# A change to a kernel

A Trainium2 kernel in raw Bass. Each change is traced through the code before it is run; then its result is given, and at the end why.

## The inputs

The reference program's inputs, by name, type and shape:

~~~text
L0_attn_x: float32 [16, 256, 128]
L0_attn_A_log: float32 [128, 16]
L0_attn_D_param: float32 [128]
L0_attn_W_bc: float32 [128, 32]
L0_attn_W_dt: float32 [128, 64]
L0_attn_W_dtproj: float32 [64, 128]
L0_attn_b_dtproj: float32 [128]
L0_ffn_gate_w: float32 [8, 128]
L0_ffn_w1: float32 [8, 128, 512]
L0_ffn_b1: float32 [8, 512]
L0_ffn_w2: float32 [8, 512, 128]
L0_ffn_b2: float32 [8, 128]
L1_attn_W_Q: float32 [128, 128]
L1_attn_W_K: float32 [128, 128]
L1_attn_W_V: float32 [128, 128]
L1_ffn_gamma: float32 [128]
L1_ffn_beta: float32 [128]
L1_ffn_Wg: float32 [8, 128]
L1_ffn_bg: float32 [8]
L1_ffn_W1: float32 [8, 512, 128]
L1_ffn_b1: float32 [8, 512]
L1_ffn_W2: float32 [8, 128, 512]
L1_ffn_b2: float32 [8, 128]
~~~

## The kernel

This version passes the check below. Parts that the changes do not touch are left out, as marked.

~~~python
from contextlib import ExitStack
import concourse.bass as bass
from concourse import mybir
ALU = mybir.AluOpType
ACT = mybir.ActivationFunctionType
AX_X = mybir.AxisListType.X
F32, F16, BF16 = mybir.dt.float32, mybir.dt.float16, mybir.dt.bfloat16
I32, U32 = mybir.dt.int32, mybir.dt.uint32
P = 128
SEQ, SLEN, D = 16, 256, 128
NTOK = SEQ * SLEN
TILES = NTOK // P
GROUPS = 8
TG = TILES // GROUPS
GC = TG * P
NS = 16
RANK = 64
NE = 8
HID = 512
HC = HID // P
HEADS, HD = 16, 8
# ... lines 22 to 32 stand in the diff
XR = 8
RR = 4
AHEAD = 6
PAIRS = 2 * TILES
# ... lines 37 to 43 stand in the diff
    def done(self, ins):
# ... lines 45 to 48 left out
    def seq(self, ins):
        self.done(ins)
        self.wait()
def build(nc, a, out):
    ctx = ExitStack()
    with ctx:
        def sb(name, shape, dt=F32):
            return ctx.enter_context(nc.sbuf_tensor(name, shape, dt))
        def ps(name, shape, dt=F32):
            return ctx.enter_context(nc.psum_tensor(name, shape, dt))
        def sem(name):
# ... lines 60 to 91 stand in the diff
        cols = sb("cols", [P, 2 + NS])
        avec = sb("avec", [P, NS])
# ... lines 94 to 104 left out
        topw = sb("topw", [P, 2, TILES])
        pair_of = sb("pair_of", [P, BLOCKS], I32)
# ... lines 107 to 122 stand in the diff
        s_sent = [sem(f"s_sent{i}") for i in range(RR)]
# ... lines 124 to 131 left out
        s_whi, s_wlo = sem("s_whi"), sem("s_wlo")
        s_var, s_rstd = sem("s_var"), sem("s_rstd")
        s_xn = sem("s_xn")
        s_xnT = sem("s_xnT")
        s_xT = sem("s_xT")
        s_lg = sem("s_lg")
        s_bc, s_parts = sem("s_bc"), sem("s_parts")
        s_low, s_lowout = sem("s_low"), sem("s_lowout")
        s_pre = sem("s_pre")
# ... lines 141 to 153 stand in the diff
        s_prod = sem("s_prod")
        s_ysum = sem("s_ysum")
# ... lines 156 to 163 stand in the diff
        s_norm = sem("s_norm")
        s_xf, s_gb = sem("s_xf"), sem("s_gb")
        s_xg = sem("s_xg")
        s_qkv, s_v = sem("s_qkv"), sem("s_v")
        s_qks, s_qke = sem("s_qks"), sem("s_qke")
        s_tran = sem("s_tran")
# ... lines 170 to 194 stand in the diff
        xn = work_all.rearrange("p (t c) -> p t c", c=D)
        x_all = x[:, :, :].rearrange("p t c -> p (t c)")
        xf = big[:, :].rearrange("p (t c) -> p t c", t=TILES)
# ... lines 198 to 204 stand in the diff
            return bass.ds(g * GC + t * P, P)
        def col(i):
            return bass.ds(i, 1)
        def ticks_of(l, g):
            return range(sum(TICKS[l][:g]), sum(TICKS[l][:g + 1]))
# ... lines 210 to 220 stand in the diff
            for i in range(CHUNK):
# ... lines 222 to 224 left out
            return ins
# ... lines 226 to 233 stand in the diff
                if b not in values:
# ... lines 235 to 238 left out
        def _(e):
            part = TILES // XIN
            for i in range(XIN):
# ... lines 242 to 248 stand in the diff
                      (b1[:, 0:NE * HC], a["b1_0"]), (b1[:, NE * HC:2 * NE * HC], a["b1_1"]),
                      (bgate[:, :], a["bg"].to_broadcast([P, NE]))]
# ... lines 251 to 272 stand in the diff
                        e.dma_start(dst, src).then_inc(s_late, 16)
# ... lines 274 to 281 left out
        @block.gpsimd
# ... lines 283 to 298 stand in the diff
            for q in range(3):
# ... lines 300 to 326 stand in the diff
                        e.wait_ge(s_inv, l * CHUNKS + c - 1)
                    highs(e, c).then_inc(s_high1, 1)
                e.wait_ge(s_rout, 16 * GROUPS * (l + 1))
                e.wait_ge(s_idx, l + 1)
# ... lines 331 to 341 stand in the diff
                for b in range(AHEAD):
# ... lines 343 to 346 left out
                    send(b)
# ... lines 348 to 355 stand in the diff
                e.wait_ge(s_var, n)
# ... lines 357 to 360 left out
                e.activation(logits_all, logits_all, ACT.Exp).then_inc(s_expout, 1)
# ... lines 362 to 386 stand in the diff
                        st.done(e.activation(logs(k), logs(k), ACT.Exp, scale=-1.0))
                    st.wait()
# ... lines 389 to 403 stand in the diff
                softplus(g)
                weights_high(2 * g + 1)
            gate_exp(1)
            def table_for(function):
                st.seq(e.activation(table[:, :], avec[0:1, 0:1], function))
            def decay_of(g, n):
# ... lines 410 to 442 stand in the diff
            e.wait_ge(s_avec, 1)
# ... lines 444 to 451 stand in the diff
                    ins = e.activation(work_all[:, tile(g, t)], x_all[:, tile(g, t)], ACT.Identity,
                                       bias=ntmp[:, col(g * TG + t)], scale=rstd[:, col(g * TG + t)])
                ins.then_inc(s_xn, 1)
# ... lines 455 to 457 left out
            for pair in range(0, GROUPS // 2 - 1):
                for par in range(2):
                    g = pair * 2 + par
                    e.wait_ge(s_xnT, g + (GROUPS + 1))
                    e.copy(xT[:, group(g)], turned(par)).then_inc(s_xT, 1)
                    normalise(g + 2)
            for g in range(GROUPS - 2, GROUPS):
                e.wait_ge(s_xnT, g + (GROUPS + 1))
                e.copy(xT[:, group(g)], turned(g % 2)).then_inc(s_xT, 1)
            rstd_of(3)
# ... lines 468 to 474 stand in the diff
            gate_exp(2)
            def head_input(g):
                e.wait_ge(s_qkv, g + 1)
                e.copy(xTg, xT[:, group(g)]).then_inc(s_xg, 1)
            def v_out(g):
                e.wait_ge(s_qkv, g + 2)
                e.copy(work[:, 2, :].rearrange("p (t c) -> p t c", t=TG), pb[:, :, 2 * D:3 * D]).then_inc(s_v, 1)
            def head_exps(g):
                for k in range(2):
                    e.wait_ge(s_qks, g * 2 + (k + 2))
                    e.activation(work[:, k, :], work[:, k, :], ACT.Exp).then_inc(s_qke, 1)
# ... lines 486 to 495 left out
            expert = experts_of(e)
# ... lines 497 to 500 left out
            for g in range(0, GROUPS):
                e.wait_ge(s_x1, g + (GROUPS + BACK + 1))
                e.dma_start(out[bass.ds(g * GC, GC), :].rearrange("(t p) d -> p t d", p=P),
                            x[:, bass.ds(g * TG, TG), :]).then_inc(s_out, 16)
            e.wait_ge(s_out, 16 * GROUPS)
# ... lines 506 to 512 stand in the diff
                for t in range(TG):
                    ins = e.transpose(dst[:, t * P:(t + 1) * P], src[:, tile(g, t)], idf[:, :])
                ins.then_inc(s_xnT, 1)
            def gate_logits(l, g, src):
                for t in range(TG):
                    at = (g * TG + t) * NE
# ... lines 519 to 521 left out
            def ranks(l):
                e.wait_ge(s_mask, l + 1)
                e.matmul(pb[:, 0, 0:TILES * NE], upper[:, :], mask[:, :], start=True, stop=True)
                e.matmul(pb[:, 1, 0:TILES * NE], ones[:, :], mask[:, :], start=True, stop=True).then_inc(s_rank, 1)
            e.wait_ge(s_xn, 1)
            to_channels(work_all, 0)
            for g in range(GROUPS):
                e.wait_ge(s_xT, g + 1)
                if g > 0:
                    e.wait_ge(s_lowout, g)
# ... lines 532 to 538 stand in the diff
                    to_channels(work_all, g + 1)
# ... lines 540 to 583 stand in the diff
                ins.then_inc(s_l1, 1)
# ... lines 585 to 606 stand in the diff
                for i in range(CHUNK):
                    e.matmul(po[:, 0:BLOCKS], low_one[:, c % 2, i, :], high_one[:, c % 2, i, :],
# ... lines 609 to 612 left out
            def to_tokens(g):
                e.wait_ge(s_yT, g + 1)
                for t in range(TG):
# ... lines 616 to 624 stand in the diff
                        b_row(g + 1, n + 2 - NS)
                    for c in range(CHUNKS):
# ... lines 627 to 635 stand in the diff
                        to_tokens(g - 1)
                y_sum(g, NS - 2)
                y_sum(g, NS - 1)
                if g == GROUPS - 1:
                    for tick in range(BLOCKS, BLOCKS + DRAIN):
                        blocks_tick(0, tick, expert)
                    to_tokens(g)
            expert = experts_of(e)
# ... lines 644 to 647 left out
            for g in range(GROUPS):
                e.wait_ge(s_xn, g + (GROUPS + 1))
# ... lines 650 to 678 left out
            def head_group(g, expert):
                for i, tick in enumerate(ticks_of(1, g)):
# ... lines 681 to 683 left out
                    for quarter in {7: (0, 1), 8: (2, 3)}.get(i, ()):
# ... lines 685 to 691 stand in the diff
            for tick in range(BLOCKS, BLOCKS + DRAIN):
                blocks_tick(1, tick, expert)
        @block.vector
        def _(e):
# ... lines 696 to 703 stand in the diff
                    ins = e.bn_stats(stats[:, bass.ds(g * TG + t, 1), :].rearrange("p a c -> p (a c)"),
                                     src[:, tile(g, t)])
                return ins
            def moments(n):
# ... lines 708 to 714 left out
                e.scalar_tensor_tensor(out=vare[:, :], in0=ntmp[:, :], scalar=0.25, in1=vare[:, :],
                                       op0=ALU.mult, op1=ALU.add).then_inc(s_var, 1)
# ... lines 717 to 748 left out
            def route(l):
# ... lines 750 to 756 left out
                two, first, second, spare = tk(place(64)), tk(place(256)), tk(place(256)), tk(place(256))
                totals, upto, dest = tk(place(256)), tk(place(256)), tk(place(256))
                over, per, ends, base = (place(n) for n in (NE * TILES, NE, NE, NE))
# ... lines 760 to 818 left out
            def combine(l, turn_, q):
                g = turn_ * BACK + q
                e.wait_ge(s_back[q], turn_ * 32 + (32 + l * (32 * GROUPS // BACK)))
                for k in range(2):
                    for t in range(TG):
                        at = x_all[:, tile(g, t)]
# ... lines 825 to 842 left out
            e.tensor_scalar(avec[:, :], avec[:, :], -1.0, None, ALU.mult).then_inc(s_avec, 1)
# ... lines 844 to 851 stand in the diff
                st.seq(e.tensor_tensor(hid[64:96, 0, :], hid[64:96, 0, :], parts[64:96, group(g)], ALU.subtract))
# ... lines 853 to 859 stand in the diff
                e.tensor_tensor(big[:, group(g)], big[:, group(g)], log, ALU.add).then_inc(s_delta, 1)
                st.seq(e.engine_nop())
            AHEAD = 2
            for g in range(AHEAD):
                normalise(work_all, x_all, g).then_inc(s_xn, 1)
            scan_input(0)
            above_zero(0)
            for pair in range(0, GROUPS // 2 - 1):
                g = pair * 2
                normalise(work_all, x_all, g + 2).then_inc(s_xn, 1)
                scan_input(g + 1)
                above_zero(g + 1)
                normalise(work_all, x_all, g + 3).then_inc(s_xn, 1)
# ... lines 873 to 877 left out
# ... lines 878 to 911 stand in the diff
                if n >= 2:
                    e.wait_ge(s_scan, g * NS + (n - 1 + NS))
                e.tensor_tensor(work[:, n % 2, :], dx, pb[:, n % 2, :], ALU.mult).then_inc(s_bx, 1)
            def scan(g, n):
                e.wait_ge(s_a, g * NS + (n + 1))
                e.wait_ge(s_bx, g * NS + (n + 1))
                if n >= 2:
                    e.wait_ge(s_prod, g * NS + (n - 1))
                for h in range(GC // SLEN):
                    sl = slice(h * SLEN, (h + 1) * SLEN)
                    ins = e.tensor_tensor_scan(work[:, 2 + n % 2, sl], decay[:, n, sl], work[:, n % 2, sl],
# ... lines 923 to 942 stand in the diff
                    scan(g, n)
                    for c in range(CHUNKS):
                        if inverted_at(c) == g * NS + n + 1:
# ... lines 946 to 954 stand in the diff
                        end_scan(g - 1)
                weigh(g, NS - 1)
# ... lines 957 to 963 stand in the diff
                        blocks_tick(0, tick)
                    end_scan(g)
# ... lines 966 to 982 left out
            def experts_input(g, step):
                for t in range(TG):
                    at, i = tile(g, t), col(g * TG + t)
# ... lines 986 to 993 left out
            for g in range(0, GROUPS - 1):
                experts_input(g + 1, 0).then_inc(s_xf, 1)
                e.wait_ge(s_xf, g + 1)
                experts_input(g, 1).then_inc(s_gb, 1)
            e.wait_ge(s_xf, GROUPS)
            experts_input(GROUPS - 1, 1).then_inc(s_gb, 1)
            e.wait_ge(s_lg, 2 * GROUPS)
            st.seq(e.tensor_tensor(logits[:, :, :], po[:, 0:TILES * NE].rearrange("p (t k) -> p t k", t=TILES),
                                   bgate[:, :].unsqueeze(1).to_broadcast([P, TILES, NE]), ALU.add))
# ... lines 1003 to 1009 stand in the diff
            def head_softmax(g, i):
                psq = pb[:, :, 0:D].rearrange("p t (h d) -> p t h d", d=HD)
                psk = pb[:, :, D:2 * D].rearrange("p t (h d) -> p t d h", d=HD)
                if i == 4:
                    e.wait_ge(s_v, g + 2)
                    e.tensor_reduce(qmax.rearrange("p (t h) -> p t h", t=TG), psq, AX_X, ALU.max)
                    st.seq(e.tensor_reduce(kmax.rearrange("p (t d) -> p t d", t=TG), psk, AX_X, ALU.max))
                    e.tensor_tensor(q_.rearrange("p (t h d) -> p t h d", t=TG, d=HD), psq,
                                    qmax.rearrange("p (t h) -> p t h", t=TG).unsqueeze(3).to_broadcast(
                                        [P, TG, HEADS, HD]), ALU.subtract).then_inc(s_qks, 1)
                    e.tensor_tensor(k_.rearrange("p (t h d) -> p t h d", t=TG, d=HD),
                                    pb[:, :, D:2 * D].rearrange("p t (h d) -> p t h d", d=HD),
                                    kmax.rearrange("p (t d) -> p t d", t=TG).unsqueeze(2).to_broadcast(
                                        [P, TG, HEADS, HD]), ALU.subtract).then_inc(s_qks, 1)
# ... lines 1024 to 1105 left out
~~~

## The check

Each version is built for the chip and then run in the instruction-level simulator with its race detector on. The run must end, and the outputs must be finite and agree with the reference within bounds. A version can fail by a data race, a semaphore race, a deadlock, NaN or inf, wrong values, a read of memory that it has not written, or a refusal by the build. The simulator fills memory that was never written with NaN and refuses most reads of bytes that still belong to an earlier tile. The race detector takes semaphore waits and drains, with what follows from them, as order. Queue order serves between TensorE's matmuls and transposes, except in the row-tile case below; on another engine it does not order a compute instruction's write after an earlier compute instruction's read, whatever the distance. It also counts as data races, when nothing orders them, two engines on one PSUM bank and 32-partition quadrant, reads included; two matmuls from different row tiles of one tiling mode into one bank and quadrant; and two Pool instructions in which different Q7 cores both read or both write the same 16 partitions, the cores being counted from each operand's start partition. A wait on an engine's compute instruction covers its earlier compute instructions. Most reads of SBUF or PSUM bytes last written under another tensor's name are refused, padding included.

## Change 1, to the kernel above

~~~diff
--- before.py
+++ after.py
@@ -22,11 +22,12 @@
 LN_EPS = 1e-5
 TOP_EPS = (1e-9, 1e-8)
 BLOCKS = 72
-TICKS = ((0, 9, 10, 10, 10, 11, 11, 11), (9,) * GROUPS)
+TICKS = ((0, 7, 10, 11, 11, 11, 11, 11), (9,) * GROUPS)
 LATE = 6
+WINDOW = 4
+CR = 4
 BPG = 9
-ROWF = 2 * D
-DRAIN = 5
+DRAIN = 6
 BACK = 4
 HR = 3
 XIN = 4
@@ -37,7 +38,7 @@
 CHUNK = 8
 CHUNKS = PAIRS // CHUNK
 POOL_HIGH = (1, 4, 6)
-assert BLOCKS >= 2 * TILES + NE - 1 and all(sum(t) == BLOCKS for t in TICKS) and BLOCKS % XR == 0 and BLOCKS % RR == 0
+assert BLOCKS >= 2 * TILES + NE - 1 and all(sum(t) == BLOCKS for t in TICKS) and BLOCKS % XR == 0 and XR % 2 == 0 and BLOCKS % RR == 0
 class Steps:
     def __init__(self, eng, sem):
         self.eng, self.sem, self.n = eng, sem, 0
@@ -60,32 +61,33 @@
             return ctx.enter_context(nc.semaphore(name))
         def dram(name, shape, dt):
             return nc.dram_tensor(name, shape, dt, kind="Internal").ap()
-        rows_dram = [dram(f"rows{l}", [NTOK, ROWF], F16) for l in range(2)]
+        rows_dram = [dram(f"rows{l}", [NTOK, D], F32) for l in range(2)]
         NRES = 2 * NTOK
+        c_dram = dram("c_rows", [NS, NTOK], F32)
         res_dram = [dram(f"results{l}", [NRES, D], F32) for l in range(2)]
         x = sb("x", [P, TILES, D])
         xT = sb("xT", [P, NTOK])
         big = sb("big", [P, NTOK])
         parts = sb("parts", [P, NTOK], BF16)
-        rows = sb("rows", [P, TILES, ROWF], F16)
         decay = sb("decay", [P, NS, GC])
+        c_ring = sb("c_ring", [P, CR, GC])
         work = sb("work", [P, 8, GC])
         w1h = sb("w1h", [P, 2 * NE * HID], F16)
         w1l = sb("w1l", [P, 2 * NE * HID], F16)
-        w2 = sb("w2", [P, 2 * NE, HC, 2, D], F16)
-        xrow = sb("xrow", [P, XR, ROWF], F16)
-        xrT = sb("xrT", [P, 2, 2 * D], F16)
+        w2 = sb("w2", [P, 2 * NE * HID])
+        b2 = sb("b2", [1, NE * D])
+        xrow = sb("xrow", [P, XR, D])
+        xrT = sb("xrT", [P, 2, 2, 2 * D], F16)
         arena = sb("arena", [P, 9 * HID // 2])
         res = sb("res", [P, RR, D])
         b1 = sb("b1", [P, 2 * NE * HC])
         idf = sb("idf", [P, P])
-        idh = sb("idh", [P, P], F16)
         table = sb("table", [1, 1])
-        ones_h = sb("ones_h", [1, P], F16)
+        ones_f = sb("ones_f", [1, P])
         upper = sb("upper", [P, P], BF16)
         ones = sb("ones", [P, P], BF16)
         pick = sb("pick", [96, 2 * NS], BF16)
-        wbc = sb("wbc", [P, 96])
+        wbc = sb("wbc", [P, P])
         wdt = sb("wdt", [P, RANK])
         wdp = sb("wdp", [RANK, D])
         gate = sb("gate", [P, 2, NE])
@@ -107,16 +109,15 @@
         row_of = sb("row_of", [P, BLOCKS], I32)
         eid = sb("eid", [1, BLOCKS], I32)
         pb = ps("pb", [P, 4, GC])
-        py = ps("py", [P, GC])
-        px = ps("px", [P, 2 * D], F16)
-        ph = ps("ph", [P, HID])
+        ph = ps("ph", [P, 2, HID])
         po = ps("po", [P, GC])
+        pz = ps("pz", [P, GC])
         s_x = [sem(f"s_xin{i}") for i in range(XIN)]
         s_small = sem("s_small")
         s_late = sem("s_late")
-        s_b2p = sem("s_b2p")
-        s_b2 = sem("s_b2")
-        s_stage = [sem(f"s_stage{i}") for i in range(8)]
+        s_b2 = [sem(f"s_b2_{i}") for i in range(2)]
+        s_w = [sem(f"s_w{i}") for i in range(2)]
+        s_stage = [sem(f"s_stage{i}") for i in range(NE)]
         s_rout = sem("s_rout")
         s_low1, s_high1, s_inv, s_idx = sem("s_low1"), sem("s_high1"), sem("s_inv"), sem("s_idx")
         s_row = [sem(f"s_row{i}") for i in range(XR)]
@@ -141,13 +142,14 @@
         s_abs, s_relu = sem("s_abs"), sem("s_relu")
         s_soft = sem("s_soft")
         s_delta = sem("s_delta")
-        s_rhi = sem("s_rhi")
-        s_rlo = sem("s_rlo")
         s_mask, s_rank = sem("s_mask"), sem("s_rank")
         s_expin, s_expout = sem("s_expin"), sem("s_expout")
         s_topw = sem("s_topw")
         s_slot = sem("s_slot")
-        s_bb, s_cb = sem("s_bb"), sem("s_cb")
+        s_bb = sem("s_bb")
+        s_cT = sem("s_cT")
+        s_cst = [sem(f"s_cst{i}") for i in range(2)]
+        s_c = [sem(f"s_c{i}") for i in range(CR)]
         s_bx = sem("s_bx")
         s_a = sem("s_a")
         s_scan = sem("s_scan")
@@ -156,8 +158,8 @@
         s_yT, s_yTT = sem("s_yT"), sem("s_yTT")
         s_att = sem("s_att")
         s_xr, s_xrout = sem("s_xr"), sem("s_xrout")
-        s_l1, s_gelu, s_hl = sem("s_l1"), sem("s_gelu"), sem("s_hl")
-        s_hh = sem("s_hh")
+        s_xl = sem("s_xl")
+        s_l1, s_gelu = sem("s_l1"), sem("s_gelu")
         s_l2, s_res = sem("s_l2"), sem("s_res")
         s_x1 = sem("s_x1")
         s_add = sem("s_add")
@@ -170,25 +172,17 @@
         s_p1, s_tsum = sem("s_p1"), sem("s_tsum")
         block = ctx.enter_context(nc.Block())
         decay_all = decay[:, :, :].rearrange("p a c -> p (a c)")
-        stage = decay_all.rearrange("p (s c) -> p s c", s=8)
         count_i, row_i = arena[:, 0:P].bitcast(I32), arena[:, P:P + 1].bitcast(I32)
         at_f = mask[:, :].bitcast(F32).rearrange("p (k q) -> p k q", k=2)
         empty = stats[:, :, :].rearrange("p t c -> p (t c)")[:, 0:BLOCKS]
-        hid = arena[:, 0:2 * HID].rearrange("p (r c) -> p r c", r=2)
-        hid_h = arena[:, 2 * HID:7 * HID // 2].bitcast(F16).rearrange("p (r c) -> p r c", r=HR)
-        hid_l = arena[:, 7 * HID // 2:9 * HID // 2].bitcast(F16).rearrange("p (r c) -> p r c", r=2)
+        hid = arena[:, 0:HR * HID].rearrange("p (r c) -> p r c", r=HR)
         low_one = arena[:, 0:CHUNK * P].bitcast(BF16).rearrange("p (r i c) -> p r i c", r=2, c=P)
         high_one, high_row = (arena[:, 2 * HID + k * CHUNK * BLOCKS:2 * HID + (k + 1) * CHUNK * BLOCKS].bitcast(BF16)
                               .rearrange("p (r i c) -> p r i c", r=2, c=BLOCKS) for k in range(2))
-        w2_all = w2[:, :, :, :, :].rearrange("p n c k d -> p (n c k d)")
-        rows_all = rows[:, :, :].rearrange("p t c -> p (t c)")
-        b2 = rows_all.bitcast(F32)[0:1, 0:NE * D]
-        b2_parts = rows_all[0:1, 2 * NE * D:4 * NE * D]
         parts_f = parts[:, :].bitcast(F32)
         wqkv = parts_f[:, 0:3 * D]
         gb = parts_f[:, 3 * D:5 * D].rearrange("p (k d) -> p k d", k=2)
-        tmp_a = hid_h[:, 0:2, :].rearrange("p r c -> p (r c)").bitcast(F32)
-        tmp_b = hid_l[:, :, :].rearrange("p r c -> p (r c)").bitcast(F32)
+        tmp_a, tmp_b = hid[:, 1, :], hid[:, 2, :]
         yT = work[:, 7, :]
         xTg = work[:, 6, :]
         work_all = work[:, :, :].rearrange("p a c -> p (a c)")
@@ -198,7 +192,9 @@
         logits_all = logits[:, :, :].rearrange("p t k -> p (t k)")
         low = res[:, :, :].rearrange("p r c -> p (r c)")[0:RANK, 0:GC]
         product = decay_all.rearrange("p (k t c) -> p k t c", k=2, t=TG)
-        SMALL = 13
+        py = pb[:, 2, :]
+        c_stage = xrow[:, :, :].rearrange("p r c -> p (r c)").rearrange("p (k c) -> p k c", k=2)
+        SMALL = 14
         def group(g):
             return bass.ds(g * GC, GC)
         def tile(g, t):
@@ -210,11 +206,11 @@
         def inverted_at(c):
             return 3 + 2 * c
         def turned(par):
-            return ph[:, :] if par else py[:, :]
+            return ph[:, 0, :] if par else py
         def xfT(par):
-            return tmp_b[:, :] if par else tmp_a[:, :]
+            return tmp_b if par else tmp_a
         def logs(g):
-            return tmp_b[:, :] if g % 2 else tmp_a[:, :]
+            return tmp_b if g % 2 else tmp_a
         def results(l, i):
             return big[:, i * GC:(i + 1) * GC] if l else decay[:, i, :]
         def highs(e, c):
@@ -226,8 +222,17 @@
         def block_at(tick, lag):
             b = tick - lag
             return b if 0 <= b < BLOCKS else None
-        def hidden(l, b):
-            return py if l == 1 and b % 2 else ph
+        def channels(l):
+            return (pz if l else pb[:, 3, :])[:, 0:2 * D]
+        def outcome(l, b):
+            return (po if l or b % 2 else pz)[:, 0:D]
+        def tick_at(g, n):
+            first = LATE if g == 1 else 0
+            here = ticks_of(0, g)
+            for i, tick in enumerate(here):
+                if n == first + (2 * i + 1) * (NS - first) // (2 * len(here)):
+                    return tick
+            return None
         def experts_of(e):
             values = {}
             def of(b):
@@ -242,7 +247,7 @@
                 e.dma_start(x[:, i * part:(i + 1) * part, :],
                             a["x"][i * part * P:(i + 1) * part * P, :].rearrange("(t p) d -> p t d", p=P))\
                     .then_inc(s_x[i], 16)
-            small = [(wbc[:, 32 * q:32 * q + 32], a["W_bc"]) for q in range(3)]
+            small = [(wbc[:, 32 * q:32 * q + 32], a["W_bc"]) for q in range(4)]
             small += [(wdt[:, :], a["W_dt"]), (wdp[:, :], a["W_dtproj"]), (gate[:, 0, :], a["gate_0"]),
                       (gate[:, 1, :], a["gate_1"]), (cols[:, 0:1], a["b_dt"]),
                       (cols[:, 1:2], a["D_param"]), (cols[:, 2:2 + NS], a["A_log"]),
@@ -251,22 +256,45 @@
             assert len(small) == SMALL
             for dst, src in small:
                 e.dma_start(dst, src).then_inc(s_small, 16)
-            for i in range(2 * NE):
-                l, n = i // NE, i % NE
-                if i >= 8:
-                    e.wait_ge(s_wlo, i - 7)
-                e.dma_start(stage[:, i % 8, 0:HID], a[f"w1_{l}"][n]).then_inc(s_stage[i % 8], 16)
-                e.dma_start(stage[:, i % 8, HID:2 * HID], a[f"w2_{l}"][n]).then_inc(s_stage[i % 8], 16)
+            def weights(l):
+                for n in range(0, NE, 2):
+                    at = slice((l * NE + n) * HID, (l * NE + n + 2) * HID)
+                    e.dma_start(w2[:, at].rearrange("p (n h) -> p n h", n=2),
+                                a[f"w2_{l}"][n:n + 2].rearrange("n p h -> p n h")).then_inc(s_w[l], 16)
+            def bias(l):
+                e.dma_start(b2[:, :], a[f"b2_{l}"]).then_inc(s_b2[l], 16)
+            for i in range(NE):
+                n = 2 * i % NE
+                e.dma_start(decay[:, 2 * i:2 * i + 2, :],
+                            a[f"w1_{2 * i // NE}"][n:n + 2].rearrange("n p h -> p n h")).then_inc(s_stage[i], 16)
+            weights(0)
+            weights(1)
+            bias(0)
             for l in range(2):
                 for g in range(GROUPS):
-                    e.wait_ge(s_rlo, l * GROUPS + g + 1)
+                    if l == 0:
+                        e.wait_ge(s_xn, g + 1)
+                    else:
+                        e.wait_ge(s_gb, g + 1)
                     e.dma_start(rows_dram[l][g * GC:(g + 1) * GC, :].rearrange("(t p) c -> p t c", p=P),
-                                rows[:, g * TG:(g + 1) * TG, :]).then_inc(s_rout, 16)
-                e.wait_ge(s_rout, 16 * GROUPS * (l + 1))
-                e.dma_start(b2, a[f"b2_{l}"]).then_inc(s_b2, 16)
+                                (xf if l else xn)[:, g * TG:(g + 1) * TG, :]).then_inc(s_rout, 16)
+                    if l == 0:
+                        e.wait_ge(s_cT, g + 1)
+                        e.dma_start(c_dram[:, group(g)], c_stage[112:128, g % 2, :]).then_inc(s_cst[g % 2], 16)
+                if l == 0:
+                    for k in range(2):
+                        e.wait_ge(s_cst[k], 16 * GROUPS // 2)
+                    for g in range(GROUPS):
+                        for n in range(NS):
+                            at = g * NS + n
+                            if at >= CR:
+                                e.wait_ge(s_prod, at - CR + 1)
+                            e.dma_start(c_ring[:, at % CR, :], c_dram[n:n + 1, group(g)].to_broadcast([P, GC]))\
+                                .then_inc(s_c[at % CR], 16)
                 for r in range(RR):
                     e.wait_ge(s_sent[r], 16 * (l + 1) * (BLOCKS // RR))
                 if l == 0:
+                    bias(1)
                     e.wait_ge(s_att, GROUPS + 1)
                     for dst, src in ((wqkv, a["wqkv"]), (gb[:, 0, :], a["gamma"].to_broadcast([P, D])),
                                      (gb[:, 1, :], a["beta"].to_broadcast([P, D]))):
@@ -283,16 +311,13 @@
         def _(e):
             st = Steps(e, s_pool)
             e.memset(ones[:, :], 1.0)
-            e.memset(ones_h[:, :], 1.0)
+            e.memset(ones_f[:, :], 1.0)
             e.memset(idf[:, :], 0.0)
-            e.memset(idh[:, :], 0.0)
             e.memset(upper[:, :], 1.0)
             e.memset(pick[:, :], 0.0)
             e.iota(count_i, pattern=[[1, P]], base=0, channel_multiplier=0)
             st.seq(e.iota(row_i, pattern=[[0, 1]], base=0, channel_multiplier=1))
             e.affine_select(out=idf[:, :], in_=idf[:, :], compare_op=ALU.not_equal, fill=1.0, base=0,
-                            pattern=[[-1, P]], channel_multiplier=1)
-            e.affine_select(out=idh[:, :], in_=idh[:, :], compare_op=ALU.not_equal, fill=1.0, base=0,
                             pattern=[[-1, P]], channel_multiplier=1)
             e.affine_select(out=upper[:, :], in_=upper[:, :], compare_op=ALU.is_gt, fill=0.0, base=0,
                             pattern=[[1, P]], channel_multiplier=-1)
@@ -300,27 +325,16 @@
                 st.seq(e.affine_select(out=pick[:, :], in_=pick[:, :], compare_op=ALU.not_equal, fill=1.0,
                                        base=-32 * q, pattern=[[-1, 2 * NS]], channel_multiplier=1))
             e.memset(eid[:, :], 0).then_inc(s_const, 1)
-            def rows_low(l, g):
-                hi, lo = (rows[:, bass.ds(g * TG, TG), k * D:(k + 1) * D] for k in range(2))
-                e.tensor_tensor(lo, (xf if l else xn)[:, bass.ds(g * TG, TG), :], hi, ALU.subtract).then_inc(s_rlo, 1)
             for i in range(2 * NE):
-                if i % 2 == 0:
-                    e.wait_ge(s_rhi, i // 2 + 1)
-                    rows_low(0, i // 2)
                 e.wait_ge(s_whi, i + 1)
                 sl = slice(i * HID, (i + 1) * HID)
-                e.tensor_tensor(w1l[:, sl], stage[:, i % 8, 0:HID], w1h[:, sl], ALU.subtract)
-                e.tensor_tensor(w2[:, i, :, 1, :], stage[:, i % 8, HID:2 * HID].rearrange("p (c d) -> p c d", c=HC),
-                                w2[:, i, :, 0, :], ALU.subtract).then_inc(s_wlo, 1)
+                e.tensor_tensor(w1l[:, sl], decay[:, i, :], w1h[:, sl], ALU.subtract).then_inc(s_wlo, 1)
             for l in range(2):
                 if l == 1:
                     for g in range(0, GROUPS):
                         e.wait_ge(s_xn, g + (GROUPS + 1))
                         e.tensor_tensor(x_all[:, group(g)], x_all[:, group(g)], work_all[:, group(g)],
                                         ALU.add).then_inc(s_add, 1)
-                    for g in range(0, GROUPS):
-                        e.wait_ge(s_rhi, g + (GROUPS + 1))
-                        rows_low(1, g)
                 e.wait_ge(s_slot, l + 1)
                 for c in POOL_HIGH if l else range(CHUNKS):
                     if l or c >= 2:
@@ -331,11 +345,11 @@
                 def fetch(b):
                     at = l * BLOCKS + b
                     if at >= XR:
-                        e.wait_ge(s_xr, at - XR + 1)
+                        e.wait_ge(s_xr, (at - XR) // 2 + 1)
                     e.indirect_dma_start(xrow[:, b % XR, :], None, rows_dram[l],
                                          bass.IndirectOffsetOnAxis(row_of[:, b:b + 1], 0)).then_inc(s_row[b % XR], 16)
                 def send(b):
-                    e.wait_ge(s_res, l * BLOCKS + b + 2)
+                    e.wait_ge(s_res, l * BLOCKS + b + 1)
                     e.indirect_dma_start(res_dram[l], bass.IndirectOffsetOnAxis(pair_of[:, b:b + 1], 0),
                                          res[:, b % RR, :], None, bounds_check=NRES - 1,
                                          oob_is_err=False).then_inc(s_sent[b % RR], 16)
@@ -348,8 +362,7 @@
         @block.scalar
         def _(e):
             st = Steps(e, s_act)
-            for free in (s_xrout, s_gelu, s_v):
-                e.sem_inc(free, 1)
+            e.sem_inc(s_v, 1)
             e.wait_ge(s_small, 16 * SMALL)
             e.activation(avec[:, :], cols[:, 2:2 + NS], ACT.Exp).then_inc(s_aexp, 1)
             def rstd_of(n):
@@ -362,25 +375,22 @@
             rstd_of(1)
             def channels_out(g):
                 e.wait_ge(s_xnT, g + 1)
-                e.copy(xT[:, group(g)], py[:, :]).then_inc(s_xT, 1)
-            def rows_high(l, g):
-                hi = rows[:, bass.ds(g * TG, TG), 0:D]
-                if l == 0:
-                    e.wait_ge(s_xn, g + 1)
-                    e.copy(hi, xn[:, bass.ds(g * TG, TG), :]).then_inc(s_rhi, 1)
-                else:
-                    e.wait_ge(s_gb, g + 1)
-                    e.copy(hi, xf[:, bass.ds(g * TG, TG), :]).then_inc(s_rhi, 1)
+                e.copy(xT[:, group(g)], py).then_inc(s_xT, 1)
             def low_out(g):
                 e.wait_ge(s_low, g + 1)
                 if g > 0:
                     e.wait_ge(s_pre, g)
                 e.copy(low, pb[0:RANK, 3, :]).then_inc(s_lowout, 1)
+            def c_out(g):
+                e.wait_ge(s_bc, g + 1)
+                if g >= 2:
+                    e.wait_ge(s_cst[g % 2], 16 * (g // 2))
+                e.copy(c_stage[96:128, g % 2, :], pb[96:128, 1, :]).then_inc(s_cT, 1)
             def softplus(g):
                 e.wait_ge(s_pre, g + 1)
                 if g >= 2:
                     e.wait_ge(s_delta, g)
-                e.activation(logs(g), ph[:, :], ACT.Abs, bias=cols[:, 0:1]).then_inc(s_abs, 1)
+                e.activation(logs(g), ph[:, 0, :], ACT.Abs, bias=cols[:, 0:1]).then_inc(s_abs, 1)
                 if g % 2:
                     e.wait_ge(s_abs, g + 1)
                     for k in (g - 1, g):
@@ -389,15 +399,12 @@
                     for k in (g - 1, g):
                         e.activation(logs(k), logs(k), ACT.Ln, bias=1.0).then_inc(s_soft, 1)
             def weights_high(i):
-                e.wait_ge(s_stage[i % 8], 32 * (i // 8 + 1))
-                sl = slice(i * HID, (i + 1) * HID)
-                e.copy(w1h[:, sl], stage[:, i % 8, 0:HID])
-                e.copy(w2[:, i, :, 0, :], stage[:, i % 8, HID:2 * HID].rearrange("p (c d) -> p c d", c=HC))\
-                    .then_inc(s_whi, 1)
+                e.wait_ge(s_stage[i // 2], 16)
+                e.copy(w1h[:, i * HID:(i + 1) * HID], decay[:, i, :]).then_inc(s_whi, 1)
             channels_out(0)
             for g in range(GROUPS):
-                rows_high(0, g)
                 low_out(g)
+                c_out(g)
                 weights_high(2 * g)
                 if g + 1 < GROUPS:
                     channels_out(g + 1)
@@ -410,33 +417,39 @@
                 e.wait_ge(s_scan, g * NS + (n + 1))
                 e.activation(decay[:, n, :], big[:, group(g)], ACT.Exp, scale=avec[:, n:n + 1]).then_inc(s_a, 1)
             def block_in(l, b):
-                e.wait_ge(s_xr, l * BLOCKS + b + 1)
-                e.copy(xrT[:, b % 2, :], px[:, :]).then_inc(s_xrout, 1)
+                pair = (l * BLOCKS + b) // 2
+                e.wait_ge(s_xr, pair + 1)
+                if pair >= 2:
+                    e.wait_ge(s_l1, 2 * pair - 2)
+                e.copy(xrT[:, pair % 2, 0, :], channels(l)).then_inc(s_xrout, 1)
             def block_gelu(l, b, expert):
                 at = l * BLOCKS + b
                 en = expert(b)
-                e.wait_ge(s_hl, at + 1)
                 e.wait_ge(s_l1, at + 1)
+                if at >= HR:
+                    e.wait_ge(s_l2, at - HR + 1)
                 for c in range(HC):
-                    ins = e.activation(hid[:, b % 2, c * P:(c + 1) * P], hidden(l, b)[:, c * P:(c + 1) * P], ACT.Gelu,
+                    ins = e.activation(hid[:, b % HR, c * P:(c + 1) * P], ph[:, b % 2, c * P:(c + 1) * P], ACT.Gelu,
                                        bias=b1[:, col(en * HC + (l * NE * HC + c))])
                 ins.then_inc(s_gelu, 1)
-                e.wait_ge(s_gelu, at + 2)
-                e.wait_ge(s_l2, at + 1)
-                e.copy(hid_h[:, b % HR, :], hid[:, b % 2, :]).then_inc(s_hh, 1)
             def blocks_tick(l, tick, expert):
-                if (b := block_at(tick, 0)) is not None:
+                if (b := block_at(tick, 0)) is not None and b % 2 == 0:
                     block_in(l, b)
-                if (b := block_at(tick, 1)) is not None:
+                if (b := block_at(tick, 2)) is not None:
                     block_gelu(l, b, expert)
-            def scan_group(g, expert):
-                for tick in ticks_of(0, g):
-                    blocks_tick(0, tick, expert)
-                if g + 1 < GROUPS:
-                    for n in range(NS):
-                        decay_of(g + 1, n)
-                    table_for(ACT.Gelu)
-                else:
+            def scan_group(g, expert, due):
+                for n in range(NS):
+                    if (tick := tick_at(g, n)) is not None:
+                        blocks_tick(0, tick, expert)
+                    if n % WINDOW == 0 and 0 < g * NS + n <= (GROUPS - 1) * NS:
+                        due.extend(range(g * NS + n - WINDOW, g * NS + n))
+                    if due and (tick is None or tick % 2 == 0):
+                        for at in due:
+                            decay_of(at // NS + 1, at % NS)
+                        due.clear()
+                        if g > 0:
+                            table_for(ACT.Gelu)
+                if g == GROUPS - 1:
                     for tick in range(BLOCKS, BLOCKS + DRAIN):
                         blocks_tick(0, tick, expert)
             e.wait_ge(s_wlo, 2 * NE)
@@ -444,8 +457,9 @@
             for n in range(NS):
                 decay_of(0, n)
             expert = experts_of(e)
+            due = []
             for g in range(GROUPS):
-                scan_group(g, expert)
+                scan_group(g, expert, due)
             rstd_of(2)
             def normalise(g):
                 for t in range(TG):
@@ -468,7 +482,6 @@
             for pair in range(0, GROUPS // 2):
                 for par in range(2):
                     g = pair * 2 + par
-                    rows_high(1, g)
                     e.wait_ge(s_xnT, g + (2 * GROUPS + 1))
                     e.wait_ge(s_lg, g + (GROUPS - 1))
                     e.copy(xfT(par), turned(par)).then_inc(s_xT, 1)
@@ -506,7 +519,6 @@
         @block.tensor
         def _(e):
             e.sem_inc(s_qkv, 1)
-            e.sem_inc(s_l2, HR)
             e.wait_ge(s_const, 1)
             e.wait_ge(s_small, 16 * SMALL)
             def to_channels(src, g, dst=py):
@@ -532,7 +544,8 @@
                 e.matmul(pb[0:RANK, 3, :], wdt[:, :], xT[:, group(g)], start=True, stop=True).then_inc(s_low, 1)
                 if g > 0:
                     e.wait_ge(s_parts, g)
-                e.matmul(pb[0:96, 2, :], wbc[:, :], xT[:, group(g)], start=True, stop=True).then_inc(s_bc, 1)
+                    e.wait_ge(s_cT, g)
+                e.matmul(pb[:, 1, :], wbc[:, :], xT[:, group(g)], start=True, stop=True).then_inc(s_bc, 1)
                 gate_logits(0, g, xT)
                 if g + 1 < GROUPS:
                     e.wait_ge(s_xn, g + 2)
@@ -540,44 +553,41 @@
                 e.wait_ge(s_lowout, g + 1)
                 if g > 0:
                     e.wait_ge(s_relu, g)
-                e.matmul(ph[:, :], wdp[:, :], low, start=True, stop=True).then_inc(s_pre, 1)
+                e.matmul(ph[:, 0, :], wdp[:, :], low, start=True, stop=True).then_inc(s_pre, 1)
             ranks(0)
             e.wait_ge(s_slot, 1)
             def spread(g, n, bank, ready, c):
                 e.matmul(pb[:, bank, :], pick[:, c + n:c + n + 1].to_broadcast([96, P]), parts[0:96, group(g)],
                          start=True, stop=True).then_inc(ready, 1)
             def b_row(g, n):
-                if 2 <= n < 4:
+                if g * NS + n >= 2:
                     e.wait_ge(s_bx, g * NS + (n - 1))
                 spread(g, n, n % 2, s_bb, 0)
-            def c_row(g, n):
-                if n >= 2:
-                    e.wait_ge(s_prod, g * NS + (n - 1))
-                spread(g, n, 2 + n % 2, s_cb, NS)
             def y_sum(g, n):
-                if n >= NS - 2:
-                    e.wait_ge(s_prod, g * NS + (n + 1))
+                e.wait_ge(s_prod, g * NS + (n + 1))
                 if n == 0:
                     e.wait_ge(s_att, g + 1)
-                e.matmul(py[:, :], idf[:, :], work[:, 4 + n % 2, :], start=(n == 0), stop=(n == NS - 1))\
+                e.matmul(py, idf[:, :], work[:, 4 + n % 2, :], start=(n == 0), stop=(n == NS - 1))\
                     .then_inc(s_ysum, 1)
             def block_turn(l, b):
                 at = l * BLOCKS + b
-                e.wait_ge(s_row[b % XR], 16 * (at // XR + 1))
-                e.wait_ge(s_xrout, at + 1)
                 for k in range(2):
-                    ins = e.transpose(px[:, k * D:(k + 1) * D], xrow[:, b % XR, k * D:(k + 1) * D], idh[:, :])
+                    e.wait_ge(s_row[(b + k) % XR], 16 * ((at + k) // XR + 1))
+                if at >= 2:
+                    e.wait_ge(s_xl, at // 2)
+                for k in range(2):
+                    ins = e.transpose(channels(l)[:, k * D:(k + 1) * D], xrow[:, (b + k) % XR, :], idf[:, :])
                 ins.then_inc(s_xr, 1)
             def block_up(l, b, expert):
                 at = l * BLOCKS + b
                 en = expert(b)
-                if b == BLOCKS - 1:
-                    e.wait_ge(s_xrout, at + 2)
-                e.wait_ge(s_gelu, at + 1 - l)
-                xh, xl = xrT[:, b % 2, 0:D], xrT[:, b % 2, D:2 * D]
+                e.wait_ge(s_xl, at // 2 + 1)
+                if at >= 2:
+                    e.wait_ge(s_gelu, at - 1)
+                xh, xl = (xrT[:, b // 2 % 2, k, b % 2 * D:(b % 2 + 1) * D] for k in range(2))
                 for c in range(HC):
                     w = bass.ds(en * HID + (l * NE * HID + c * P), P)
-                    o = hidden(l, b)[:, c * P:(c + 1) * P]
+                    o = ph[:, b % 2, c * P:(c + 1) * P]
                     e.matmul(o, w1h[:, w], xh, start=True, stop=False)
                     e.matmul(o, w1h[:, w], xl, start=False, stop=False)
                     ins = e.matmul(o, w1l[:, w], xh, start=False, stop=True)
@@ -585,22 +595,21 @@
             def block_down(l, b, expert):
                 at = l * BLOCKS + b
                 en = expert(b)
-                e.wait_ge(s_hl, at + 3)
-                e.wait_ge(s_res, at + 1)
-                both, high = po[:, 0:2 * D], po[:, 0:D]
-                e.matmul(both, ones_h[:, :], b2_parts[:, bass.ds(en * (2 * D), 2 * D)], start=True, stop=False)
+                e.wait_ge(s_gelu, at + 1)
+                if at >= 2:
+                    e.wait_ge(s_res, at - 1 + l)
+                e.matmul(outcome(l, b), ones_f[:, :], b2[:, bass.ds(en * D, D)], start=True, stop=False)
                 for c in range(HC):
-                    w = en * (2 * HID) + (l * NE * 2 * HID + c * 2 * D)
-                    hh, hl = hid_h[:, b % HR, c * P:(c + 1) * P], hid_l[:, b % 2, c * P:(c + 1) * P]
-                    e.matmul(high, hl, w2_all[:, bass.ds(w, D)], start=False, stop=False)
-                    ins = e.matmul(both, hh, w2_all[:, bass.ds(w, 2 * D)], start=False, stop=(c == HC - 1))
+                    w = bass.ds(en * HID + (l * NE * HID + c * D), D)
+                    ins = e.matmul(outcome(l, b), hid[:, b % HR, c * P:(c + 1) * P], w2[:, w],
+                                   start=False, stop=(c == HC - 1))
                 ins.then_inc(s_l2, 1)
             def blocks_tick(l, tick, expert):
-                if (b := block_at(tick, 0)) is not None:
+                if (b := block_at(tick, 0)) is not None and b % 2 == 0:
                     block_turn(l, b)
-                if (b := block_at(tick, 1)) is not None:
+                if (b := block_at(tick, 2)) is not None:
                     block_up(l, b, expert)
-                if (b := block_at(tick, 3)) is not None:
+                if (b := block_at(tick, 4)) is not None:
                     block_down(l, b, expert)
             def invert(l, c):
                 e.wait_ge(s_low1, l * CHUNKS + c + 1)
@@ -616,9 +625,7 @@
                     ins = e.transpose(py[:, t * P:(t + 1) * P], yT[:, t * P:(t + 1) * P], idf[:, :])
                 ins.then_inc(s_yTT, 1)
             def scan_group(g, expert):
-                ticks = ticks_of(0, g)
                 for n in range(NS):
-                    c_row(g, n)
                     if n + 2 < NS:
                         b_row(g, n + 2)
                     elif g + 1 < GROUPS:
@@ -627,9 +634,10 @@
                         if inverted_at(c) == g * NS + n:
                             invert(0, c)
                     if n == LATE and g == 1:
-                        e.wait_ge(s_b2p, 1)
-                    if (i := n - (LATE if g == 1 else 0)) in range(len(ticks)):
-                        blocks_tick(0, ticks[i], expert)
+                        e.wait_ge(s_b2[0], 16)
+                        e.wait_ge(s_w[0], 8 * NE)
+                    if (tick := tick_at(g, n)) is not None:
+                        blocks_tick(0, tick, expert)
                     if n >= 2:
                         y_sum(g, n - 2)
                     if n == 0 and g > 0:
@@ -685,7 +693,8 @@
                         head_sum(g, quarter)
             for c in range(CHUNKS):
                 invert(1, c)
-            e.wait_ge(s_b2p, 2)
+            e.wait_ge(s_b2[1], 16)
+            e.wait_ge(s_w[1], 8 * NE)
             expert = experts_of(e)
             for g in range(GROUPS):
                 head_group(g, expert)
@@ -696,8 +705,7 @@
             st = Steps(e, s_dve)
             e.sem_inc(s_scan, NS)
             e.sem_inc(s_x1, BACK)
-            e.sem_inc(s_hl, 2)
-            for free in (s_delta, s_res, s_att, s_qks, s_tran):
+            for free in (s_delta, s_att, s_qks, s_tran):
                 e.sem_inc(free, 1)
             def stats_of(src, g):
                 for t in range(TG):
@@ -844,8 +852,8 @@
             def scan_input(g):
                 e.wait_ge(s_bc, g + 1)
                 pg, left = parts[0:96, group(g)], hid[0:96, 0, :]
-                st.seq(e.tensor_copy(pg, pb[0:96, 2, :]))
-                e.tensor_tensor(left, pb[0:96, 2, :], pg, ALU.subtract).then_inc(s_parts, 1)
+                st.seq(e.tensor_copy(pg, pb[0:96, 1, :]))
+                e.tensor_tensor(left, pb[0:96, 1, :], pg, ALU.subtract).then_inc(s_parts, 1)
                 e.wait_ge(s_parts, g + 1)
                 e.tensor_copy(parts[32:64, group(g)], hid[32:64, 0, :])
                 st.seq(e.tensor_copy(parts[64:96, group(g)], hid[64:96, 0, :]))
@@ -853,7 +861,7 @@
                 st.seq(e.tensor_copy(parts[64:96, group(g)], hid[64:96, 0, :]))
             def above_zero(g):
                 e.wait_ge(s_abs, g + 1)
-                e.tensor_scalar(big[:, group(g)], ph[:, :], cols[:, 0:1], 0.0, ALU.add, ALU.max).then_inc(s_relu, 1)
+                e.tensor_scalar(big[:, group(g)], ph[:, 0, :], cols[:, 0:1], 0.0, ALU.add, ALU.max).then_inc(s_relu, 1)
             def soft(g, log):
                 e.wait_ge(s_soft, g + 1)
                 e.wait_ge(s_relu, g + 1)
@@ -878,34 +886,26 @@
             above_zero(GROUPS - 1)
             for g in (GROUPS - 2, GROUPS - 1):
                 soft(g, logs(g))
-            e.wait_ge(s_rlo, GROUPS)
+            e.wait_ge(s_rout, 16 * GROUPS)
             e.wait_ge(s_lg, GROUPS)
             st.seq(e.tensor_copy(logits_all, po[:, 0:TILES * NE]))
             route(0)
             def block_out(l, b):
                 at = l * BLOCKS + b
-                e.wait_ge(s_l2, at + (HR + 1))
+                e.wait_ge(s_l2, at + 1)
                 if at >= RR:
                     e.wait_ge(s_sent[b % RR], 16 * (at // RR))
-                e.tensor_reduce(res[:, b % RR, :], po[:, 0:2 * D].rearrange("p (k d) -> p d k", k=2), AX_X, ALU.add)\
-                    .then_inc(s_res, 1)
-            def b2_in(l):
-                e.wait_ge(s_b2, 16 * (l + 1))
-                hi, lo = (b2_parts.rearrange("p (n k d) -> p n k d", n=NE, k=2)[:, :, k, :] for k in range(2))
-                b = b2.rearrange("p (n d) -> p n d", n=NE)
-                st.seq(e.tensor_copy(hi, b))
-                e.tensor_tensor(lo, b, hi, ALU.subtract).then_inc(s_b2p, 1)
-            def block_split(l, b):
-                at = l * BLOCKS + b
-                e.wait_ge(s_hh, at + 1)
-                e.wait_ge(s_l2, at + 2)
-                e.tensor_tensor(hid_l[:, b % 2, :], hid[:, b % 2, :], hid_h[:, b % HR, :], ALU.subtract)\
-                    .then_inc(s_hl, 1)
+                e.tensor_copy(res[:, b % RR, :], outcome(l, b)).then_inc(s_res, 1)
+            def block_low(l, b):
+                pair = (l * BLOCKS + b) // 2
+                e.wait_ge(s_xrout, pair + 1)
+                e.tensor_tensor(xrT[:, pair % 2, 1, :], channels(l), xrT[:, pair % 2, 0, :], ALU.subtract)\
+                    .then_inc(s_xl, 1)
             def blocks_tick(l, tick):
-                if (b := block_at(tick, 4)) is not None:
+                if (b := block_at(tick, 1)) is not None and b % 2 == 0:
+                    block_low(l, b)
+                if (b := block_at(tick, 5)) is not None:
                     block_out(l, b)
-                if (b := block_at(tick, 2)) is not None:
-                    block_split(l, b)
             dx = work[:, 6, :]
             def drive(g, n):
                 e.wait_ge(s_bb, g * NS + (n + 1))
@@ -923,20 +923,20 @@
                                                0.0, ALU.mult, ALU.add)
                 ins.then_inc(s_scan, 1)
             def weigh(g, n):
-                e.wait_ge(s_cb, g * NS + (n + 1))
+                at = g * NS + n
+                e.wait_ge(s_c[at % CR], 16 * (at // CR + 1))
                 e.wait_ge(s_scan, g * NS + (n + 1 + NS))
                 if n >= 2:
                     e.wait_ge(s_ysum, g * NS + (n - 1))
-                e.tensor_tensor(work[:, 4 + n % 2, :], work[:, 2 + n % 2, :], pb[:, 2 + n % 2, :],
+                e.tensor_tensor(work[:, 4 + n % 2, :], work[:, 2 + n % 2, :], c_ring[:, at % CR, :],
                                 ALU.mult).then_inc(s_prod, 1)
             def begin_scan(g):
                 st.seq(e.tensor_tensor(dx, big[:, group(g)], xT[:, group(g)], ALU.mult))
                 drive(g, 0)
             def end_scan(g):
                 e.wait_ge(s_yTT, g + 1)
-                e.tensor_tensor(x_all[:, group(g)], x_all[:, group(g)], py[:, :], ALU.add).then_inc(s_att, 1)
+                e.tensor_tensor(x_all[:, group(g)], x_all[:, group(g)], py, ALU.add).then_inc(s_att, 1)
             def scan_group(g):
-                ticks = ticks_of(0, g)
                 for n in range(NS):
                     if n + 1 < NS:
                         drive(g, n + 1)
@@ -946,9 +946,8 @@
                             lows(0, c)
                     if inverted_at(CHUNKS) == g * NS + n + 1:
                         rows_at(0)
-                        b2_in(0)
-                    if (i := n - (LATE if g == 1 else 0)) in range(len(ticks)):
-                        blocks_tick(0, ticks[i])
+                    if (tick := tick_at(g, n)) is not None:
+                        blocks_tick(0, tick)
                     if n >= 1:
                         weigh(g, n - 1)
                     if n == 1 and g > 0:
@@ -957,7 +956,7 @@
                 if g + 1 < GROUPS:
                     begin_scan(g + 1)
                 e.wait_ge(s_ysum, g * NS + NS)
-                e.scalar_tensor_tensor(out=yT, in0=xT[:, group(g)], scalar=cols[:, 1:2], in1=py[:, :],
+                e.scalar_tensor_tensor(out=yT, in0=xT[:, group(g)], scalar=cols[:, 1:2], in1=py,
                                        op0=ALU.mult, op1=ALU.add).then_inc(s_yT, 1)
                 if g == GROUPS - 1:
                     for tick in range(BLOCKS, BLOCKS + DRAIN):
@@ -1003,7 +1002,6 @@
             e.wait_ge(s_add, GROUPS)
             route(1)
             rows_at(1)
-            b2_in(1)
             q_, k_, v_, t_, o_ = (work[:, i, :] for i in range(5))
             qmax, kmax, qsum, ksum = (work[:, 5, i * 64:i * 64 + n] for i, n in enumerate((64, 32, 64, 32)))
             full = [P, HEADS, HD, HD]
~~~

### Trace

1. Hunks in order.
 - Constants: TICKS, WINDOW, CR, DRAIN 6; ROWF goes.
 - Buffers: fp32 `rows_dram`, `c_dram`, `c_ring`, fp32 `w2`, own `b2`, fp32 `xrow`, four-part `xrT`, `ones_f`, wider `wbc`; `rows` and `idh` go.
 - PSUM: `ph` two banks, new `pz`; `px` goes and `py` becomes pb bank 2.
 - Semaphores: `s_xl`, `s_cT`, `s_cst`, `s_c`, `s_w`, `s_b2` pairs; `s_hl`, `s_hh`, `s_rhi`, `s_rlo`, `s_cb` go.
 - Views: `hid` has three slots, `tmp_a`/`tmp_b` are slots 1 and 2, `c_stage` is a view of xrow.
 - Sync: pairwise w1 into decay, direct w2 and b2, rows straight from xn/xf, C rows through DRAM.
 - Pool: no `rows_low`; new fetch and send counts.
 - Scalar: `c_out`, paired `block_in`, decays in windows.
 - Tensor: paired turn, fp32 down, no `c_row`.
 - Vector: `block_low`, plain `block_out`, `weigh` from c_ring.

2. Space. PSUM: pb 4 + ph 2 + po 1 + pz 1 = 8 banks, exactly full. SBUF per partition: c_ring +8192, b2 +4096, xrT +1024, ones +256, wbc +128, rows -16384, idh -256; w2 stays 32768 and xrow 4096. The net shrinks, so it fits.

3. Tick schedule. The sums are 0+7+10+55 = 72. For g=1, `first + (2i+1)*10//14` gives n = 6, 8, 9, 11, 12, 13, 15. Ten ticks give 0, 2, 4, 5, 7, 8, 10, 12, 13, 15, and eleven give 0, 2, 3, 5, 6, 8, 9, 10, 12, 13, 15. All are distinct, so no tick is dropped, and all three engines use the same function. Block 71 leaves at tick 76, inside 72..77.

4. Weights. `decay[:, 2*i:2*i+2, :]` holds 16 tiles; `weights_high(i)` waits `s_stage[i // 2]` at 16, and Pool follows by s_whi. The first decay write waits `s_wlo` at 16, so staging is read first. w2 takes four DMAs per layer, 64 counts, equal to `8 * NE`. The list `small` grew by one and SMALL is 14. `bias(1)` overwrites b2 only after every `s_sent` of layer 0, which implies every layer 0 down is done.

5. C path. wbc holds four copies, so partitions 112:128 of pb bank 1 are the C columns (old pick column NS+n). ACT reads 96:128 while DVE reads 0:96. Is that a bank conflict? The Trainium skill's PSUM page makes the conflict unit bank and 32-partition quadrant, and these are disjoint. The next write waits both `s_parts` and `s_cT` at g. c_stage reuse at g=2 waits `s_cst[0]` 16, and the store for g=2 issues only after that copy, so no two stores share a count in flight.

6. Does Pool's first fetch overwrite c_stage while its stores are still reading? Pool waits s_rout, which does not cover store 7. It also waits `s_idx`; the printed `rows_at(0)` sits at g=1, n=2 on DVE. Before it DVE ran weigh(0,0), which waits `s_c[0]`, filled by a DMA issued after sync waited `s_cst[k]` at 64 for both k. If s_idx comes from `rows_at`, whose body is left out but whose name and place fit, the stores are complete. The bytes stay in tensor xrow.

7. c_ring: load at waits `s_prod >= at-3`, the weigh of at-4. For at=4 that is 1; weigh waits 16*(4//4+1)=32. One load per slot is in flight. The skill's DMA page warns against two DMAs on one semaphore with partial waits; here the next load cannot issue before the previous wait was met. c_dram reads follow the full s_cst.

8. Rows. xn is work; DVE's new `e.wait_ge(s_rout, 16 * GROUPS)` holds writes to work until the stores land. In layer 1, stores from xf follow s_gb, and Pool waits s_rout 256 before fetching.

9. Bank 1 before `b_row(0,1)`: must c_out(7) be done? ACT's softplus(7) follows c_out(7), DVE waits s_soft 8 before route, and PE waits s_slot. Closed. Later b_rows wait `s_bx >= at-1`, the drive of at-2 in the same bank; at=16 needs 15, that is, drive(0,14).

10. Block pipeline, layer 0. Turn at=0 writes pb bank 3, last read by low_out, which PE already waited for. Turn at=2 waits s_xl 1: DVE has read the bank, and ACT before it through s_xrout. block_in for pair 2 waits `s_l1 >= 2`, so blocks 0 and 1, slot 0's readers, are finished. block_up at=2 waits s_gelu 1 for ph slot 0. gelu at=3 waits s_l2 1 for hid slot 0. down at=2 waits s_res 1 for pz; at=3 waits 2 for po. out at=0 waits s_l2 1. The removed initial increments match these thresholds: send now waits b+1.

11. po also carries the inversion result. Block 1's down follows rows fetched after s_idx, so DVE's reading precedes. The hid slots overlap low_one and high_one; gelu waits s_l1, issued by PE after all inverts (the last at g=1, n=1).

12. Layer 1. channels is pz, last read by out(70); PE's ranks(1) waits s_mask from DVE after it. Outcome is po alone, and down waits `s_res >= at`, the previous out. That out is DVE tick t for PE tick t, needing PE only to t-1, the same relation as the former lag 3 against 4. py in bank 2 meets the transposes before qkv; the last odd copy is waited for by s_xT ahead of the logits.

13. Fetch: at=8 waits s_xr 1; turn 0 read both slots 0 and 1. Fetch(b+6) comes before send(b) if the four hidden lines hold the loop they appear to hold. Turn at even tick t needs row t+1, fetched after send(t-6), whose out is at DVE tick t-1. No cycle.

14. Decay windows. At g=0, n=4 ACT emits decay(1,0..3) after scan(0,0..3). The last extension is at 112, giving 108..111; tick 61 is odd there, so it flushes at n=1, before DVE needs decay(7,12). ACT tick t waits PE tick t, which waits DVE tick t-1, whose scans need only decays already flushed. s_a stays in order.

15. Operands. block_low has one PSUM input and F16 SBUF output; transposes are fp32 with fp32 idf; down is fp32 on both sides, with K=1 bias as earlier. The offsets `en*HID + c*D` match w2's layout. py's accumulation shares its bank only with to_tokens, bracketed by s_yT and s_att.

16. Weighing: no printed place fails. Riskiest is c_stage inside xrow, closed by `e.wait_ge(s_cst[k], 16 * GROUPS // 2)` and s_c ahead of `rows_at(0)`. The remaining doubt is in left-out lines naming removed objects or the layer 1 head order. The forecast is a pass.

Verdict before the run: it passes the check (chance of passing: 82 in 100).

### Result

The version passed the check. It also gave the right result on a Trainium2 chip.

## Why change 1 passed

A near version failed with a data race:

~~~text
RaceCondition: Single-core race (core 0)
READ(work) without proper synchronization with prior op WRITE(work) which is DVE instruction #266, but this READ is only synchronized with DVE instructions through #263.
Prior Instruction I-22571 : DVE TensorTensor wait:S[s_scan]>=17 out=[dt.float32@work_set+2048:[[4096, 128], [1, 512]]] in=[dt.float32@work_set+1024:[[4096, 128], [1, 512]], dt.float32@c_ring_set:[[2048, 128], [1, 512]]] op=AluOpType.mult  update:S[s_prod]++1
[cut]
~~~

From that version to this one:

~~~diff
--- before.py
+++ after.py
@@ -565,6 +565,5 @@
                 spread(g, n, n % 2, s_bb, 0)
             def y_sum(g, n):
-                if n >= NS - 2:
-                    e.wait_ge(s_prod, g * NS + (n + 1))
+                e.wait_ge(s_prod, g * NS + (n + 1))
                 if n == 0:
                     e.wait_ge(s_att, g + 1)
~~~

The easiest place to break is the read of the weighed product. `weigh(g, n)` on the Vector engine writes `work[:, 4 + n % 2, :]` and increments `s_prod`; `y_sum(g, n)` on TensorE reads that slot.

In the earlier kernel `c_row(g, n)` ran on TensorE before `y_sum(g, n - 2)` and waited `s_prod` at `g * NS + (n - 1)`, exactly the count that sum needs. Only the last two sums of a group, whose counts no `c_row` wait ahead of them covered, waited in `y_sum` under `if n >= NS - 2:`. Change 1 deletes `c_row`, and with it that order. This version makes `e.wait_ge(s_prod, g * NS + (n + 1))` unconditional.

The near version kept the condition. Its message names a write with `wait:S[s_scan]>=17`, output at `work_set+2048` and an input from `c_ring_set`: `weigh(0, 0)`, slot 4. The reader is not named; likely it is the matmul of `y_sum(0, 0)`, which there waited only on `s_att`. It was ordered through DVE instruction #263, while the write is #266.

The deciding rule is in the Trainium skill: engines are ordered only by semaphores. A chip run of the near version: not run.

The trace in hindsight. The trace reached a pass without closing the riskiest read. Step 1 records "no `c_row`", but no later step lists the `s_prod` wait inside it or quotes the new unconditional wait in `y_sum`; step 15 treats only py's bank, and step 16 ranks c_stage first.

Recounted: 72 ticks, 64 counts for `s_w`, `rows_at(0)` at g=1, n=2, and 108..111 for the last decay window all hold.

Steps 6 and 13 rested on left-out lines, the body of `rows_at` and Pool's fetch loop. The pass shows no race or deadlock there in the simulator, and the chip run gave the right result.

To carry over. When a change deletes a matmul that carried a semaphore wait, list the later instructions on that engine that relied on the wait, and check that a wait at or ahead of each now covers its operand on every trip, not only where a condition already did so.
